# Conditional projection, top-8 routing over 64 experts, bias mix and residual

A Trainium2 kernel in raw Bass, and a series of changes to it.

The kernel takes the 64 batches as 32 pairs through a pipeline of steps: four unrolled steps, a hardware loop of seven trips of four steps, and two closing steps. In step i, pair i is transposed in eight slots (two batches by four 512-column pieces) into the four banks `xt_ps`, split into `xt_hi` by ScalarE and `xt_lo` by VectorE, and contracted with the router over time into `zt_ps`, the last piece's contraction falling in step i+1. Pair i-1 meanwhile goes through logits, softmax and top 8, and pair i-2 is projected into `p_ps`, scaled and added to x by `finish`. The sync engine loads x into the eight-place ring `x_sb` and stores `out_sb`, while GpSimd picks the conditioned weights and forms `x_lo`. All engines are ordered by explicit semaphores whose awaited values are counted from the pair and slot numbers.

## The reference

~~~python
import numpy as np
import jax
import jax.numpy as jnp
def _softmax(x, axis=-1):
    return jax.nn.softmax(x, axis=axis)
def _gelu(x):
    return jax.nn.gelu(x, approximate=True)
def _silu(x):
    return jax.nn.silu(x)
def _sigmoid(x):
    return jax.nn.sigmoid(x)
def _layernorm(x, axis=-1, eps=1e-05):
    m = jnp.mean(x, axis=axis, keepdims=True)
    v = jnp.var(x, axis=axis, keepdims=True)
    return (x - m) / jnp.sqrt(v + eps)
def _scatter_add(tgt, idx, src, axis=0):
    return tgt.at[idx].add(src)
def _segment_sum(src, seg, n):
    return jax.ops.segment_sum(src, seg, n)
kernel_name = 'mk_adaln_ffn_d1_seqx_r2_8be9c0'
def setup_inputs(seed: int=0):
    np.random.seed(seed)
    _w = jnp.asarray
    def _rec_inputs():
        import jax
        import jax.numpy as jnp
        _rk = jax.random.key(seed)
        x = -7.109e-05 + 0.9999 * jax.random.normal(jax.random.fold_in(_rk, 1), (64, 128, 2048), jnp.float32)
        _lenS = 128 - jax.random.randint(jax.random.fold_in(_rk, 7), (64,), 0, max(1, 128 // 4) + 1, jnp.int32)
        _lenS2 = 128 - jax.random.randint(jax.random.fold_in(_rk, 8), (64,), 0, max(1, 128 // 4) + 1, jnp.int32)
        itok_B_0_15 = jax.random.randint(jax.random.fold_in(_rk, 11), (64,), 0, 16, jnp.int32)
        return (x, itok_B_0_15)
    x, itok_B_0_15 = _rec_inputs()
    def _L0_cond_setup():
        import jax, jax.numpy as jnp
        import numpy as np
        B, C, T = (64, 128, 2048)
        S, D = (16, 128)
        key = jax.random.key(seed)
        k1, k2, k3 = jax.random.split(key, 3)
        x = jax.random.normal(k1, (B, C, T), dtype=jnp.float32)
        condition = jax.random.randint(k2, (B,), 0, S, dtype=jnp.int64)
        bound = float(np.sqrt(6.0 / C))
        weights = jax.random.uniform(k3, (S, C, D), dtype=jnp.float32, minval=-bound, maxval=bound)
        return {'x': x, 'condition': condition, 'weights': weights}
    _L0_cond_all = _L0_cond_setup()
    _L0_cond_in = {k: v for k, v in _L0_cond_all.items() if k in ('weights',)}
    del _L0_cond_all
    def _L0_ffn_setup():
        import jax, jax.numpy as jnp
        import numpy as np
        K_TOP = 8
        key = jax.random.key(seed)
        k1, k2, k3 = jax.random.split(key, 3)
        B, S, H, E = (4, 2048, 2048, 64)
        hidden_states = jax.random.normal(k1, (B, S, H), dtype=jnp.float32)
        router_weight = jax.random.normal(k2, (E, H), dtype=jnp.float32)
        router_bias = jnp.zeros((E,), dtype=jnp.float32)
        expert_bias = jax.random.normal(k3, (E, H), dtype=jnp.float32) * 0.1
        return {'hidden_states': hidden_states, 'router_weight': router_weight, 'router_bias': router_bias, 'expert_bias': expert_bias}
    _L0_ffn_all = _L0_ffn_setup()
    _L0_ffn_in = {k: v for k, v in _L0_ffn_all.items() if k in ('router_weight', 'router_bias', 'expert_bias')}
    del _L0_ffn_all
    return {'x': x, 'itok_B_0_15': itok_B_0_15, 'L0_cond_weights': _L0_cond_in['weights'], 'L0_ffn_router_weight': _L0_ffn_in['router_weight'], 'L0_ffn_router_bias': _L0_ffn_in['router_bias'], 'L0_ffn_expert_bias': _L0_ffn_in['expert_bias']}
def reference(x, itok_B_0_15, L0_cond_weights, L0_ffn_router_weight, L0_ffn_router_bias, L0_ffn_expert_bias):
    import jax
    import jax.numpy as jnp
    def _L0_cond_ref(x, condition, weights):
        import jax, jax.numpy as jnp
        import numpy as np
        B, C, T = (64, 128, 2048)
        S, D = (16, 128)
        W = weights[condition]
        return jnp.einsum('bct,bcd->bdt', x, W)
    def _L0_ffn_ref(hidden_states, router_weight, router_bias, expert_bias):
        import jax, jax.numpy as jnp
        import numpy as np
        K_TOP = 8
        B, S, H = hidden_states.shape
        E = router_weight.shape[0]
        T = B * S
        flat = hidden_states.reshape(T, H)
        logits = jnp.einsum('th,eh->te', flat, router_weight) + router_bias
        scores = jax.nn.softmax(logits, axis=-1)
        topk_w, topk_idx = jax.lax.top_k(scores, K_TOP)
        w_sum = topk_w.sum(axis=-1, keepdims=True)
        w_dense = jnp.zeros((T, E), dtype=scores.dtype).at[jnp.arange(T)[:, None], topk_idx].add(topk_w)
        bias_mix = jnp.einsum('te,eh->th', w_dense, expert_bias)
        out = flat * w_sum + bias_mix
        return out.reshape(B, S, H)
    x = x + _L0_ffn_ref(_L0_cond_ref(x, itok_B_0_15, L0_cond_weights), L0_ffn_router_weight, L0_ffn_router_bias, L0_ffn_expert_bias)
    return x
_drawn_inputs = setup_inputs
def setup_inputs(seed=0):
    import zlib
    import numpy as np
    out = dict(_drawn_inputs(seed))
    spreads = {'L0_ffn_router_bias': (0.0, 0.1)}
    factors = {}
    for name, (base, spread) in spreads.items():
        noise = np.random.default_rng([zlib.crc32(name.encode()), seed]).standard_normal(out[name].shape)
        drawn = base * np.exp(spread * noise) if base else spread * noise
        out[name] = jnp.asarray(drawn.astype(out[name].dtype))
    for name, factor in factors.items():
        out[name] = (out[name] * factor).astype(out[name].dtype)
    return out
~~~

## The kernel

This version passes the check below.

~~~python
from contextlib import ExitStack
import concourse.bass as bass
from concourse import mybir
F32 = mybir.dt.float32
F32R = mybir.dt.float32r
I32 = mybir.dt.int32
ALU = mybir.AluOpType
ACT = mybir.ActivationFunctionType
AX = mybir.AxisListType
P = 128
PIECE = 512
LOWEST = -3.0e38
XRING = 8
UNROLL = 4
def adaln_router(nc, x, condition, weights, router_weight, router_bias, expert_bias, out):
    B, C, T = x.shape
    S, _, D = weights.shape
    E = router_weight.shape[0]
    PIECES = T // PIECE
    SLOTS = 2 * PIECES
    BLOCKS = PIECE // P
    TB = T // P
    HALF = T // 2
    PH = PIECES // 2
    LOOPS = B // 2 // UNROLL - 1
    assert C == P and D == P and E == 64 and B % (2 * UNROLL) == 0 and PIECES == 4
    with ExitStack() as ctx:
        def sb(name, shape, dt=F32):
            return ctx.enter_context(nc.sbuf_tensor(name, shape, dt))
        def bank(name):
            return ctx.enter_context(nc.psum_tensor(name, [P, PIECE], F32))
        def sem(name):
            return ctx.enter_context(nc.semaphore(name))
        ident = sb("ident", [P, P])
        cond_sb = sb("cond_sb", [1, B], I32)
        bias_sb = sb("bias_sb", [P, E])
        router_hl = sb("router_hl", [P, TB, 2, E], F32R)
        expert_hl = sb("expert_hl", [P, T], F32R)
        w_all_hl = sb("w_all_hl", [P, 2, S, D], F32R)
        x_sb = sb("x_sb", [P, XRING, T])
        x_hi = sb("x_hi", [P, 2, T], F32R)
        x_lo = sb("x_lo", [P, 2, T], F32R)
        out_sb = sb("out_sb", [P, 2, T])
        w_sb = sb("w_sb", [P, 4, D])
        w_hl = sb("w_hl", [P, 8, 2, D], F32R)
        xt_hi = sb("xt_hi", [P, 2, BLOCKS, 2, P], F32R)
        xt_lo = sb("xt_lo", [P, 2, BLOCKS, 2, P], F32R)
        kept_t_hi = sb("kept_t_hi", [P, 2, 2, P], F32R)
        kept_t_lo = sb("kept_t_lo", [P, 2, 2, P], F32R)
        w_sum = sb("w_sum", [P, 2, 2])
        zt_sb = sb("zt_sb", [P, 2, P])
        z_sb = sb("z_sb", [P, 2, E])
        logits = sb("logits", [P, 2, E])
        rest = sb("rest", [P, 2, E])
        top8 = sb("top8", [P, 2, 8])
        neg_max = sb("neg_max", [P, 2])
        e_all = sb("e_all", [P, 2, E])
        e_rest = sb("e_rest", [P, 2, E])
        e_kept = sb("e_kept", [P, 2, E])
        sums = sb("sums", [P, 2, 2])
        inv_sums = sb("inv_sums", [P, 2, 2])
        kept_twice = sb("kept_twice", [P, 2, 2, E])
        w_all = out_sb[:, 0, :].rearrange("p (s d) -> p s d", s=S)
        expert_sb = out_sb[:, 1, :]
        router_sb = x_sb[0:E, XRING - 1, :]
        xt_ps = [bank(f"xt_ps{i}") for i in range(4)]
        p_ps = [bank(f"p_ps{i}") for i in range(2)]
        zt_ps = bank("zt_ps")
        scores_ps = bank("scores_ps")
        z_ps = scores_ps[:, 0:4 * E]
        logits_ps = scores_ps[:, 4 * E:6 * E]
        kept_t_ps = scores_ps[:, 0:2 * P]
        x_loaded = [sem(f"x_loaded{i}") for i in range(XRING)]
        first_half_loaded = [sem(f"first_half_loaded{i}") for i in range(2)]
        out_stored = [sem(f"out_stored{i}") for i in range(2)]
        router_loaded = sem("router_loaded")
        w_loaded = sem("w_loaded")
        expert_loaded = sem("expert_loaded")
        bias_loaded = sem("bias_loaded")
        cond_loaded = sem("cond_loaded")
        ident_zero = sem("ident_zero")
        ident_ready = sem("ident_ready")
        router_in_ps = sem("router_in_ps")
        router_hi_ready = sem("router_hi_ready")
        router_ready = sem("router_ready")
        expert_hi_ready = sem("expert_hi_ready")
        expert_ready = sem("expert_ready")
        w_all_hi_ready = sem("w_all_hi_ready")
        w_all_ready = sem("w_all_ready")
        x_lo_ready = sem("x_lo_ready")
        xt_in_ps = sem("xt_in_ps")
        xt_hi_ready = sem("xt_hi_ready")
        xt_lo_ready = sem("xt_lo_ready")
        p_ready = sem("p_ready")
        finished = sem("finished")
        routed = sem("routed")
        x_hi_ready = sem("x_hi_ready")
        w_hl_ready = sem("w_hl_ready")
        w_ready = sem("w_ready")
        zt_ready = sem("zt_ready")
        z_in_ps = sem("z_in_ps")
        z_ready = sem("z_ready")
        logits_in_ps = sem("logits_in_ps")
        logits_ready = sem("logits_ready")
        top8_ready = sem("top8_ready")
        rest_ready = sem("rest_ready")
        neg_max_ready = sem("neg_max_ready")
        exp_ready = sem("exp_ready")
        e_kept_ready = sem("e_kept_ready")
        inv_ready = sem("inv_ready")
        kept_ready = sem("kept_ready")
        w_sum_ready = sem("w_sum_ready")
        kept_t_in_ps = sem("kept_t_in_ps")
        kept_t_hi_ready = sem("kept_t_hi_ready")
        kept_t_ready = sem("kept_t_ready")
        def is_loop(m):
            return not isinstance(m, int)
        def wait(eng, s, value):
            if is_loop(value) or value > 0:
                eng.wait_ge(s, value)
        def steps(eng, step):
            for j in range(-UNROLL, 0):
                i = UNROLL + j
                step(0, j, True, i >= 1, i >= 2)
            with eng.Fori(0, LOOPS) as m:
                for j in range(UNROLL):
                    step(m, j, True, True, True)
            step(LOOPS, 0, False, True, True)
            step(LOOPS, 1, False, False, True)
        def first(m, o):
            return not is_loop(m) and 4 * m + o == 0
        def loads(m, o, r):
            return 16 * (m + (2 * o + r) // XRING + 1)
        block = ctx.enter_context(nc.Block())
        @block.sync
        def _(sp):
            def load(m, o, r):
                b = 8 * m + 2 * o + r
                wait(sp, finished, PIECES * (b - XRING + 1))
                place = (2 * o + r) % XRING
                sp.dma_start(x_sb[:, place, :], x[b, :, :]).then_inc(x_loaded[place], 16)
            def store(m, o, r):
                b = 8 * m + 2 * o + r
                for h in range(2):
                    sp.wait_ge(finished, PIECES * b + PH * (h + 1))
                    sp.dma_start(out[b, :, h * HALF:(h + 1) * HALF],
                                 out_sb[:, r, h * HALF:(h + 1) * HALF]).then_inc(out_stored[r], 16)
            sp.dma_start(router_sb, router_weight).then_inc(router_loaded, 16)
            for h, landed in ((0, first_half_loaded), (1, x_loaded)):
                for r in range(2):
                    cols = slice(h * HALF, (h + 1) * HALF)
                    sp.dma_start(x_sb[:, r, cols], x[r, :, cols]).then_inc(landed[r], 16)
            sp.dma_start(cond_sb[:, :], condition).then_inc(cond_loaded, 16)
            sp.dma_start(w_all, weights.rearrange("s c d -> c s d")).then_inc(w_loaded, 16)
            load(0, 1, 0)
            load(0, 1, 1)
            sp.dma_start(bias_sb[:, :], router_bias.to_broadcast([P, E])).then_inc(bias_loaded, 16)
            for r in range(2):
                sp.dma_start(expert_sb[r * E:(r + 1) * E, :], expert_bias).then_inc(expert_loaded, 16)
            load(0, 2, 0)
            load(0, 2, 1)
            sp.wait_ge(router_in_ps, 1)
            for r in range(2):
                load(0, 3, r)
                store(0, 0, r)
            with sp.Fori(0, LOOPS) as m:
                for i in range(UNROLL, 2 * UNROLL):
                    for r in range(2):
                        load(m, i, r)
                        store(m, i - 3, r)
            for o in range(1, UNROLL):
                for r in range(2):
                    store(LOOPS, o, r)
            for s in out_stored:
                sp.wait_ge(s, 16 * B)
        @block.tensor
        def _(pe):
            def transposes(m, o, v):
                r, n = v % 2, v // 2
                if first(m, o) and n == 0:
                    pe.wait_ge(first_half_loaded[r], 16)
                if n == (PH if first(m, o) else 0):
                    pe.wait_ge(x_loaded[(2 * o + r) % XRING], loads(m, o, r))
                wait(pe, xt_lo_ready, SLOTS * (4 * m + o) + v - 3)
                for q in range(BLOCKS):
                    c0 = n * PIECE + q * P
                    last = pe.transpose(xt_ps[v % 4][:, q * P:(q + 1) * P],
                                        x_sb[:, (2 * o + r) % XRING, c0:c0 + P], ident[:, :])
                last.then_inc(xt_in_ps, 1)
            def route(m, o, n):
                i = 4 * m + o
                if n == 0:
                    wait(pe, zt_ready, i)
                pe.wait_ge(xt_lo_ready, SLOTS * i + 2 * n + 2)
                for q in range(BLOCKS):
                    t = n * BLOCKS + q
                    for xt in (xt_hi, xt_lo):
                        last = pe.matmul(zt_ps[:, 0:2 * P],
                                         router_hl[:, t, :, :].rearrange("p a e -> p (a e)"),
                                         xt[:, n % 2, q, :, :].rearrange("p r c -> p (r c)"),
                                         start=(t == 0 and xt is xt_hi),
                                         stop=(t == TB - 1 and xt is xt_lo))
                last.then_inc(routed, 1)
            def turn_z(m, o):
                i = 4 * m + o
                wait(pe, kept_t_ready, i)
                wait(pe, logits_ready, i)
                pe.wait_ge(zt_ready, i + 1)
                for r in range(2):
                    last = pe.transpose(z_ps[:, r * 2 * E:(r + 1) * 2 * E], zt_sb[:, r, :], ident[:, :])
                last.then_inc(z_in_ps, 1)
            def score(m, o):
                i = 4 * m + o
                pe.wait_ge(w_ready, 2 * i + 2)
                pe.wait_ge(z_ready, i + 1)
                for r in range(2):
                    last = pe.matmul(logits_ps[:, r * E:(r + 1) * E], w_sb[:, (2 * o + r) % 4, :],
                                     z_sb[:, r, :], start=True, stop=True)
                last.then_inc(logits_in_ps, 1)
            def turn_kept(m, o):
                i = 4 * m + o
                pe.wait_ge(kept_ready, 2 * i + 2)
                for r in range(2):
                    last = pe.transpose(kept_t_ps[:, r * P:(r + 1) * P],
                                        kept_twice[:, r, :, :].rearrange("p a e -> p (a e)"), ident[:, :])
                last.then_inc(kept_t_in_ps, 1)
            def project(m, o, v):
                r, n = v // PIECES, v % PIECES
                b = 8 * m + 2 * o + r
                pe.wait_ge(x_lo_ready, PIECES * b + n + 1)
                wait(pe, finished, PIECES * b + n - 1)
                acc = p_ps[n % 2][:, :]
                cols = slice(n * PIECE, (n + 1) * PIECE)
                w = w_hl[:, (2 * o + r) % 8, :, :]
                if n == 0:
                    pe.wait_ge(w_hl_ready, b + 1)
                pe.matmul(acc, w[:, 0, :], x_hi[:, r, cols], start=True, stop=False)
                pe.matmul(acc, w[:, 0, :], x_lo[:, r, cols], start=False, stop=False)
                pe.matmul(acc, w[:, 1, :], x_hi[:, r, cols], start=False, stop=False)
                if v == 0:
                    pe.wait_ge(kept_t_ready, 4 * m + o + 1)
                pe.matmul(acc, kept_t_hi[:, o % 2, r, :], expert_hl[:, cols], start=False, stop=False)
                pe.matmul(acc, kept_t_lo[:, o % 2, r, :], expert_hl[:, cols],
                          start=False, stop=True).then_inc(p_ready, 1)
            pe.wait_ge(ident_ready, 1)
            pe.wait_ge(router_loaded, 16)
            for t in range(TB):
                q = t % (TB // 2)
                last = pe.transpose(p_ps[t // (TB // 2)][:, q * E:(q + 1) * E],
                                    router_sb[:, t * P:(t + 1) * P], ident[0:E, 0:E])
            last.then_inc(router_in_ps, 1)
            def step(m, j, new, mid, old):
                i = UNROLL + j
                for v in range(SLOTS):
                    if new:
                        transposes(m, i, v)
                    if mid and v == 3:
                        score(m, i - 1)
                    if mid and v == 7:
                        turn_kept(m, i - 1)
                    if old:
                        if i == 2 and v == 0:
                            pe.wait_ge(expert_ready, 1)
                        project(m, i - 2, v)
                    if mid and v == 1:
                        turn_z(m, i - 1)
                    if mid and v == 0:
                        route(m, i - 1, PIECES - 1)
                    if new and v in ((2, 4, 6) if old else (3, 5, 7)):
                        if i == 0 and v == 3:
                            pe.wait_ge(router_ready, 2)
                        route(m, i, v // 2 - 1)
            steps(pe, step)
        @block.scalar
        def _(act):
            def xt_high(m, o, v):
                r, n = v % 2, v // 2
                i = 4 * m + o
                act.wait_ge(xt_in_ps, SLOTS * i + v + 1)
                wait(act, routed, PIECES * i + n - 1)
                act.copy(xt_hi[:, n % 2, :, r, :],
                         xt_ps[v % 4][:, :].rearrange("p (q c) -> p q c", c=P)).then_inc(xt_hi_ready, 1)
            def x_high(m, o, r, h):
                b = 8 * m + 2 * o + r
                act.wait_ge(x_loaded[(2 * o + r) % XRING], loads(m, o, r))
                wait(act, p_ready, PIECES * (b - 1))
                cols = slice(h * HALF, (h + 1) * HALF)
                act.copy(x_hi[:, r, cols], x_sb[:, (2 * o + r) % XRING, cols]).then_inc(x_hi_ready, 1)
            def zt_copy(m, o):
                i = 4 * m + o
                act.wait_ge(routed, PIECES * (i + 1))
                act.copy(zt_sb[:, :, :], zt_ps[:, 0:2 * P].rearrange("p (r c) -> p r c", r=2)).then_inc(zt_ready, 1)
            def exponentials(m, o):
                i = 4 * m + o
                wait(act, inv_ready, i)
                act.wait_ge(neg_max_ready, i + 1)
                for r in range(2):
                    act.activation(e_all[:, r, :], logits[:, r, :], ACT.Exp, bias=neg_max[:, r:r + 1],
                                   accum_out=sums[:, 1, r:r + 1]).then_inc(exp_ready, 1)
                act.wait_ge(rest_ready, 2 * i + 2)
                for r in range(2):
                    act.activation(e_rest[:, r, :], rest[:, r, :], ACT.Exp,
                                   bias=neg_max[:, r:r + 1]).then_inc(exp_ready, 1)
            def kept_high(m, o):
                i = 4 * m + o
                wait(act, p_ready, SLOTS * (i - 1))
                act.wait_ge(kept_t_in_ps, i + 1)
                act.copy(kept_t_hi[:, o % 2, :, :],
                         kept_t_ps.rearrange("p (r c) -> p r c", r=2)).then_inc(kept_t_hi_ready, 1)
            def norm(m, o):
                i = 4 * m + o
                wait(act, kept_t_in_ps, i)
                act.wait_ge(inv_ready, i + 1)
                for r in range(2):
                    act.mul(kept_twice[:, r, :, :], e_kept[:, r, :].unsqueeze(1).to_broadcast([P, 2, E]),
                            inv_sums[:, 0, r:r + 1]).then_inc(kept_ready, 1)
                wait(act, finished, SLOTS * (i - 1))
                for r in range(2):
                    act.mul(w_sum[:, o % 2, r:r + 1], sums[:, 0, r:r + 1],
                            inv_sums[:, 1, r:r + 1]).then_inc(w_sum_ready, 1)
            act.wait_ge(router_in_ps, 1)
            for g in range(2):
                act.copy(router_hl[:, g * TB // 2:(g + 1) * TB // 2, 0, :],
                         p_ps[g][:, :].rearrange("p (t e) -> p t e", e=E)).then_inc(router_hi_ready, 1)
            def step(m, j, new, mid, old):
                i = UNROLL + j
                for v in range(SLOTS):
                    if i == 0 and v == 7:
                        act.wait_ge(w_loaded, 16)
                        act.copy(w_all_hl[:, 0, :, :], w_all).then_inc(w_all_hi_ready, 1)
                    if i == 1 and v == 4:
                        act.wait_ge(expert_loaded, 32)
                        act.copy(expert_hl[:, :], expert_sb).then_inc(expert_hi_ready, 1)
                    if mid and v == 1:
                        zt_copy(m, i - 1)
                    if new:
                        xt_high(m, i, v)
                    if mid and v == 6:
                        norm(m, i - 1)
                    if mid and v == 7:
                        kept_high(m, i - 1)
                    if old and v in (0, 2):
                        x_high(m, i - 2, 1, v // 2)
                    if mid and v in (5, 6):
                        x_high(m, i - 1, 0, v - 5)
                    if mid and v == 4:
                        exponentials(m, i - 1)
            steps(act, step)
        @block.vector
        def _(dve):
            def xt_low(m, o, v):
                r, n = v % 2, v // 2
                dve.wait_ge(xt_hi_ready, SLOTS * (4 * m + o) + v + 1)
                dve.tensor_tensor(xt_lo[:, n % 2, :, r, :], xt_ps[v % 4][:, :].rearrange("p (q c) -> p q c", c=P),
                                  xt_hi[:, n % 2, :, r, :].bitcast(F32), ALU.subtract).then_inc(xt_lo_ready, 1)
            def z_sum(m, o):
                dve.wait_ge(z_in_ps, 4 * m + o + 1)
                dve.tensor_reduce(z_sb[:, :, :], z_ps.rearrange("p (r a e) -> p r e a", r=2, a=2),
                                  AX.X, ALU.add).then_inc(z_ready, 1)
            def add_bias(m, o):
                i = 4 * m + o
                dve.wait_ge(logits_in_ps, i + 1)
                wait(dve, exp_ready, 4 * i)
                dve.tensor_tensor(logits[:, :, :], logits_ps.rearrange("p (r e) -> p r e", r=2),
                                  bias_sb[:, :].unsqueeze(1).to_broadcast([P, 2, E]),
                                  ALU.add).then_inc(logits_ready, 1)
            def top(m, o):
                for r in range(2):
                    dve.max(top8[:, r, :], logits[:, r, :]).then_inc(top8_ready, 1)
                dve.wait_ge(top8_ready, 2 * (4 * m + o) + 2)
                dve.tensor_scalar(neg_max[:, :], top8[:, :, 0], -1.0, None,
                                  ALU.mult).then_inc(neg_max_ready, 1)
                for r in range(2):
                    dve.match_replace(rest[:, r, :], top8[:, r, :], logits[:, r, :],
                                      LOWEST).then_inc(rest_ready, 1)
            def keep(m, o):
                i = 4 * m + o
                dve.wait_ge(exp_ready, 4 * i + 4)
                for r in range(2):
                    dve.scalar_tensor_tensor(e_kept[:, r, :], e_all[:, r, :], 1.0, e_rest[:, r, :],
                                             ALU.mult, ALU.subtract,
                                             accum_out=sums[:, 0, r:r + 1]).then_inc(e_kept_ready, 1)
                dve.wait_ge(e_kept_ready, 2 * i + 2)
                dve.reciprocal(inv_sums[:, :, :], sums[:, :, :]).then_inc(inv_ready, 1)
            def kept_low(m, o):
                dve.wait_ge(kept_t_hi_ready, 4 * m + o + 1)
                dve.tensor_tensor(kept_t_lo[:, o % 2, :, :],
                                  kept_t_ps.rearrange("p (r c) -> p r c", r=2),
                                  kept_t_hi[:, o % 2, :, :].bitcast(F32), ALU.subtract).then_inc(kept_t_ready, 1)
            def finish(m, o, v):
                r, n = v // PIECES, v % PIECES
                cols = slice(n * PIECE, (n + 1) * PIECE)
                if v == 0:
                    dve.wait_ge(w_sum_ready, 2 * (4 * m + o) + 2)
                if n == 0:
                    wait(dve, out_stored[r], 32 * (4 * m + o))
                dve.wait_ge(p_ready, SLOTS * (4 * m + o) + v + 1)
                dve.scalar_tensor_tensor(out_sb[:, r, cols], p_ps[n % 2][:, :], w_sum[:, o % 2, r:r + 1],
                                         x_sb[:, (2 * o + r) % XRING, cols],
                                         ALU.mult, ALU.add).then_inc(finished, 1)
            for g in range(2):
                dve.wait_ge(router_hi_ready, g + 1)
                dve.tensor_tensor(router_hl[:, g * TB // 2:(g + 1) * TB // 2, 1, :],
                                  p_ps[g][:, :].rearrange("p (t e) -> p t e", e=E),
                                  router_hl[:, g * TB // 2:(g + 1) * TB // 2, 0, :].bitcast(F32),
                                  ALU.subtract).then_inc(router_ready, 1)
            def step(m, j, new, mid, old):
                i = UNROLL + j
                for v in range(SLOTS):
                    if i == 1 and v == 0:
                        dve.wait_ge(w_all_hi_ready, 1)
                        dve.tensor_tensor(w_all_hl[:, 1, :, :], w_all, w_all_hl[:, 0, :, :].bitcast(F32),
                                          ALU.subtract).then_inc(w_all_ready, 1)
                    if i == 1 and v == 5:
                        dve.wait_ge(expert_hi_ready, 1)
                        dve.tensor_tensor(expert_hl[E:2 * E, :], expert_sb[E:2 * E, :],
                                          expert_hl[E:2 * E, :].bitcast(F32),
                                          ALU.subtract).then_inc(expert_ready, 1)
                    if new:
                        xt_low(m, i, v)
                    if mid and v == 7:
                        kept_low(m, i - 1)
                    if mid and v == 2:
                        z_sum(m, i - 1)
                    if mid and v == 3:
                        if i == 1:
                            dve.wait_ge(bias_loaded, 16)
                        add_bias(m, i - 1)
                        dve.wait_ge(logits_ready, 4 * m + i)
                    if mid and v == 5:
                        keep(m, i - 1)
                    if old:
                        if i == 2 and v == 0:
                            dve.wait_ge(w_all_ready, 1)
                            dve.wait_ge(expert_ready, 1)
                        finish(m, i - 2, v)
                    if mid and v == 3:
                        top(m, i - 1)
            steps(dve, step)
        @block.gpsimd
        def _(pool):
            pool.memset(ident[:, :], 0.0).then_inc(ident_zero, 1)
            pool.wait_ge(ident_zero, 1)
            pool.affine_select(out=ident[:, :], in_=ident[:, :], compare_op=ALU.not_equal, fill=1.0, base=0,
                               pattern=[[-1, P]], channel_multiplier=1).then_inc(ident_ready, 1)
            pool.wait_ge(cond_loaded, 16)
            pool.wait_ge(w_all_ready, 1)
            def pick_weights(m, o, r):
                b = 8 * m + 2 * o + r
                w = w_hl[:, (2 * o + r) % 8, :, :]
                wait(pool, p_ready, PIECES * (b - 7))
                s = pool.value_load(cond_sb[0:1, bass.ds(b, 1)], min_val=0, max_val=S - 1)
                pool.tensor_copy(w, w_all_hl[:, :, bass.ds(s, 1), :].rearrange("p h a d -> p h (a d)")
                                 .bitcast(F32)).then_inc(w_hl_ready, 1)
                pool.wait_ge(w_hl_ready, b + 1)
                wait(pool, logits_in_ps, 4 * m + o - 1)
                pool.tensor_tensor(w_sb[:, (2 * o + r) % 4, :], w[:, 0, :].bitcast(F32),
                                   w[:, 1, :].bitcast(F32), ALU.add).then_inc(w_ready, 1)
            def x_low(m, o, r):
                b = 8 * m + 2 * o + r
                for n in range(PIECES):
                    cols = slice(n * PIECE, (n + 1) * PIECE)
                    if n % PH == 0:
                        pool.wait_ge(x_hi_ready, 2 * b + n // PH + 1)
                    pool.tensor_tensor(x_lo[:, r, cols], x_sb[:, (2 * o + r) % XRING, cols],
                                       x_hi[:, r, cols].bitcast(F32), ALU.subtract).then_inc(x_lo_ready, 1)
            def step(m, j, new, mid, old):
                i = UNROLL + j
                if old:
                    x_low(m, i - 2, 1)
                if new:
                    for r in range(2):
                        pick_weights(m, i, r)
                if mid:
                    x_low(m, i - 1, 0)
            steps(pool, step)
_INS = ["x", "itok_B_0_15", "L0_cond_weights", "L0_ffn_router_weight", "L0_ffn_router_bias", "L0_ffn_expert_bias"]
def kernel(**inputs):
    import numpy as np
    import concourse.bacc as bacc
    from concourse.bass_utils import run_bass_kernel_spmd
    nc = bacc.Bacc("TRN2", target_bir_lowering=False, num_devices=1)
    arrays, aps = {}, []
    for name in _INS:
        a = np.ascontiguousarray(inputs[name])
        if a.ndim == 1:
            a = a.reshape(1, -1)
        arrays[name] = a
        aps.append(nc.dram_tensor(name, a.shape, mybir.dt.from_np(a.dtype), kind="ExternalInput").ap())
    shape = inputs["x"].shape
    aps.append(nc.dram_tensor("out", shape, F32, kind="ExternalOutput").ap())
    adaln_router(nc, *aps)
    r = run_bass_kernel_spmd(nc, [arrays], core_ids=[0])
    return r.results[0]["out"]
~~~

## The check

Each version is built for the chip and then run in the instruction-level simulator with its race detector on. The run must end, and the outputs must be finite and agree with the reference within bounds. A version can fail by a data race (a PSUM bank conflict among them), a semaphore race, a deadlock, NaN or inf, wrong values, a read of memory that it has not written, or a refusal by the build. The simulator fills memory that was never written with NaN and refuses most reads of bytes that still belong to an earlier tile.

## Change 1, to the kernel above

This one passes the check and is taken as given; a later change starts from it.

~~~diff
--- before.py
+++ after.py
@@ -22,6 +22,9 @@
     TB = T // P
     HALF = T // 2
     PH = PIECES // 2
+    PLAIN = PIECES - 1
+    RUN = P
+    GROUPS = C // 32
     LOOPS = B // 2 // UNROLL - 1
     assert C == P and D == P and E == 64 and B % (2 * UNROLL) == 0 and PIECES == 4
     with ExitStack() as ctx:
@@ -38,6 +41,7 @@
         expert_hl = sb("expert_hl", [P, T], F32R)
         w_all_hl = sb("w_all_hl", [P, 2, S, D], F32R)
         x_sb = sb("x_sb", [P, XRING, T])
+        x_turn = sb("x_turn", [P, 2, 2, GROUPS, RUN])
         x_hi = sb("x_hi", [P, 2, T], F32R)
         x_lo = sb("x_lo", [P, 2, T], F32R)
         out_sb = sb("out_sb", [P, 2, T])
~~~

## Change 2, on top of change 1

~~~diff
--- before.py
+++ after.py
@@ -12,6 +12,7 @@
 LOWEST = -3.0e38
 XRING = 8
 UNROLL = 4
+TURNED = 1
 def adaln_router(nc, x, condition, weights, router_weight, router_bias, expert_bias, out):
     B, C, T = x.shape
     S, _, D = weights.shape
@@ -76,6 +77,7 @@
         kept_t_ps = scores_ps[:, 0:2 * P]
         x_loaded = [sem(f"x_loaded{i}") for i in range(XRING)]
         first_half_loaded = [sem(f"first_half_loaded{i}") for i in range(2)]
+        x_turn_loaded = [sem(f"x_turn_loaded{i}") for i in range(2)]
         out_stored = [sem(f"out_stored{i}") for i in range(2)]
         router_loaded = sem("router_loaded")
         w_loaded = sem("w_loaded")
@@ -93,6 +95,7 @@
         w_all_ready = sem("w_all_ready")
         x_lo_ready = sem("x_lo_ready")
         xt_in_ps = sem("xt_in_ps")
+        relaid_in_ps = sem("relaid_in_ps")
         xt_hi_ready = sem("xt_hi_ready")
         xt_lo_ready = sem("xt_lo_ready")
         p_ready = sem("p_ready")
@@ -149,28 +152,44 @@
                     sp.wait_ge(finished, PIECES * b + PH * (h + 1))
                     sp.dma_start(out[b, :, h * HALF:(h + 1) * HALF],
                                  out_sb[:, r, h * HALF:(h + 1) * HALF]).then_inc(out_stored[r], 16)
+            x_pairs = x.rearrange("(i r) (g c) t -> i c (r g) t", r=2, c=32)
+            def load_turned(m, o):
+                i = 4 * m + o
+                wait(sp, relaid_in_ps, 2 * (i - 1))
+                for a in range(GROUPS):
+                    t0 = TURNED * PIECE + a * RUN
+                    sp.dma_start(x_turn[32 * a:32 * (a + 1), o % 2, :, :, :].rearrange("p r g s -> p (r g) s"),
+                                 x_pairs[i, :, :, t0:t0 + RUN]).then_inc(x_turn_loaded[o % 2], 16)
             sp.dma_start(router_sb, router_weight).then_inc(router_loaded, 16)
             for h, landed in ((0, first_half_loaded), (1, x_loaded)):
                 for r in range(2):
                     cols = slice(h * HALF, (h + 1) * HALF)
                     sp.dma_start(x_sb[:, r, cols], x[r, :, cols]).then_inc(landed[r], 16)
+                if h == 0:
+                    load_turned(0, 0)
             sp.dma_start(cond_sb[:, :], condition).then_inc(cond_loaded, 16)
             sp.dma_start(w_all, weights.rearrange("s c d -> c s d")).then_inc(w_loaded, 16)
             load(0, 1, 0)
             load(0, 1, 1)
+            load_turned(0, 1)
             sp.dma_start(bias_sb[:, :], router_bias.to_broadcast([P, E])).then_inc(bias_loaded, 16)
             for r in range(2):
                 sp.dma_start(expert_sb[r * E:(r + 1) * E, :], expert_bias).then_inc(expert_loaded, 16)
             load(0, 2, 0)
             load(0, 2, 1)
+            load_turned(0, 2)
             sp.wait_ge(router_in_ps, 1)
             for r in range(2):
                 load(0, 3, r)
+                if r == 0:
+                    load_turned(0, 3)
                 store(0, 0, r)
             with sp.Fori(0, LOOPS) as m:
                 for i in range(UNROLL, 2 * UNROLL):
                     for r in range(2):
                         load(m, i, r)
+                        if r == 0:
+                            load_turned(m, i)
                         store(m, i - 3, r)
             for o in range(1, UNROLL):
                 for r in range(2):
@@ -181,6 +200,8 @@
         def _(pe):
             def transposes(m, o, v):
                 r, n = v % 2, v // 2
+                if n == TURNED:
+                    return
                 if first(m, o) and n == 0:
                     pe.wait_ge(first_half_loaded[r], 16)
                 if n == (PH if first(m, o) else 0):
@@ -250,8 +271,12 @@
             pe.wait_ge(router_loaded, 16)
             for t in range(TB):
                 q = t % (TB // 2)
-                last = pe.transpose(p_ps[t // (TB // 2)][:, q * E:(q + 1) * E],
-                                    router_sb[:, t * P:(t + 1) * P], ident[0:E, 0:E])
+                if t // BLOCKS == TURNED:
+                    block_of_router = router_sb[:, TURNED * PIECE:(TURNED + 1) * PIECE].rearrange(
+                        "e (k j) -> e j k", k=P)[:, t % BLOCKS, :]
+                else:
+                    block_of_router = router_sb[:, t * P:(t + 1) * P]
+                last = pe.transpose(p_ps[t // (TB // 2)][:, q * E:(q + 1) * E], block_of_router, ident[0:E, 0:E])
             last.then_inc(router_in_ps, 1)
             def step(m, j, new, mid, old):
                 i = UNROLL + j
@@ -280,7 +305,10 @@
             def xt_high(m, o, v):
                 r, n = v % 2, v // 2
                 i = 4 * m + o
-                act.wait_ge(xt_in_ps, SLOTS * i + v + 1)
+                if n == TURNED:
+                    act.wait_ge(relaid_in_ps, 2 * i + v - 2 * TURNED + 1)
+                else:
+                    act.wait_ge(xt_in_ps, 2 * PLAIN * i + (v if n < TURNED else v - 2) + 1)
                 wait(act, routed, PIECES * i + n - 1)
                 act.copy(xt_hi[:, n % 2, :, r, :],
                          xt_ps[v % 4][:, :].rearrange("p (q c) -> p q c", c=P)).then_inc(xt_hi_ready, 1)
@@ -357,6 +385,15 @@
                 dve.wait_ge(xt_hi_ready, SLOTS * (4 * m + o) + v + 1)
                 dve.tensor_tensor(xt_lo[:, n % 2, :, r, :], xt_ps[v % 4][:, :].rearrange("p (q c) -> p q c", c=P),
                                   xt_hi[:, n % 2, :, r, :].bitcast(F32), ALU.subtract).then_inc(xt_lo_ready, 1)
+            def relay(m, o, v):
+                r = v % 2
+                i = 4 * m + o
+                if v == 2 * TURNED:
+                    dve.wait_ge(x_turn_loaded[o % 2], 16 * GROUPS * (2 * m + o // 2 + 1))
+                wait(dve, xt_lo_ready, SLOTS * i + v - 3)
+                dve.transpose(xt_ps[v % 4][:, :].rearrange("p (q g c) -> p q g c", g=GROUPS, c=32),
+                              x_turn[:, o % 2, r, :, :].rearrange("p g (c q) -> p q g c", c=32)
+                              ).then_inc(relaid_in_ps, 1)
             def z_sum(m, o):
                 dve.wait_ge(z_in_ps, 4 * m + o + 1)
                 dve.tensor_reduce(z_sb[:, :, :], z_ps.rearrange("p (r a e) -> p r e a", r=2, a=2),
@@ -440,6 +477,8 @@
                         finish(m, i - 2, v)
                     if mid and v == 3:
                         top(m, i - 1)
+                    if new and (v + 2) // 2 == TURNED:
+                        relay(m, i, v + 2)
             steps(dve, step)
         @block.gpsimd
         def _(pool):
~~~

The change loads the second piece of each batch into `x_turn` and has VectorE transpose it into `xt_ps` in 32×32 blocks instead of TensorE. Two things are to be checked: whether each `load_turned` into a half of `x_turn` starts only after the `relay` calls reading that half, and whether `relay` and `block_of_router` assign the same time index to each partition and block.

`load_turned(m, o)` fills one half of `x_turn` for pair i=4m+o, and `relay` reads that half for slots 2 and 3, adding 1 to `relaid_in_ps` each time. The half's earlier readers belong to pair i-2, whose second increment makes the count 2(i-2)+2, the awaited `2 * (i - 1)`. `relay` in turn awaits 64 per load over the i//2+1 loads into its half. Pairs 0 and 1 await nothing, and pairs 2 and 3 await the relays of pairs 0 and 1, which use only DMAs issued earlier. From pair 4 on, the `load` just before already awaits a `finished` from v = 3 of step i-2, which VectorE reaches after those relays. Each half is therefore read out before it is refilled.

Partition 32a+c of `x_turn` holds times 512+128a+s. VectorE transposes in 32×32 blocks, as the Trainium skill's page "VectorE: DVE Perf Modes" states. With s=4c+q the view puts time 512+128a+4k+q on partition 32a+k of block q, which is 512+4p+q on partition p. The router view by `(k j)` puts column 512+4k+j on partition k of block j, the same time. `xt_high` awaits two counts of `relaid_in_ps` and six of `xt_in_ps` per pair, as many as are given.

Verdict: it passes the check.

Result: the version passed the check.

## Change 3, on top of change 2

~~~diff
--- before.py
+++ after.py
@@ -12,7 +12,7 @@
 LOWEST = -3.0e38
 XRING = 8
 UNROLL = 4
-TURNED = 1
+RELAID = 1
 def adaln_router(nc, x, condition, weights, router_weight, router_bias, expert_bias, out):
     B, C, T = x.shape
     S, _, D = weights.shape
@@ -23,8 +23,8 @@
     TB = T // P
     HALF = T // 2
     PH = PIECES // 2
-    PLAIN = PIECES - 1
-    RUN = P
+    PLAIN = PIECES - RELAID
+    RUN = RELAID * P
     GROUPS = C // 32
     LOOPS = B // 2 // UNROLL - 1
     assert C == P and D == P and E == 64 and B % (2 * UNROLL) == 0 and PIECES == 4
@@ -155,18 +155,18 @@
             x_pairs = x.rearrange("(i r) (g c) t -> i c (r g) t", r=2, c=32)
             def load_turned(m, o):
                 i = 4 * m + o
-                wait(sp, relaid_in_ps, 2 * (i - 1))
+                wait(sp, relaid_in_ps, 2 * RELAID * (i - 1))
                 for a in range(GROUPS):
-                    t0 = TURNED * PIECE + a * RUN
+                    t0 = PLAIN * PIECE + a * RUN
                     sp.dma_start(x_turn[32 * a:32 * (a + 1), o % 2, :, :, :].rearrange("p r g s -> p (r g) s"),
                                  x_pairs[i, :, :, t0:t0 + RUN]).then_inc(x_turn_loaded[o % 2], 16)
             sp.dma_start(router_sb, router_weight).then_inc(router_loaded, 16)
             for h, landed in ((0, first_half_loaded), (1, x_loaded)):
+                if h == 1:
+                    load_turned(0, 0)
                 for r in range(2):
                     cols = slice(h * HALF, (h + 1) * HALF)
                     sp.dma_start(x_sb[:, r, cols], x[r, :, cols]).then_inc(landed[r], 16)
-                if h == 0:
-                    load_turned(0, 0)
             sp.dma_start(cond_sb[:, :], condition).then_inc(cond_loaded, 16)
             sp.dma_start(w_all, weights.rearrange("s c d -> c s d")).then_inc(w_loaded, 16)
             load(0, 1, 0)
@@ -200,7 +200,7 @@
         def _(pe):
             def transposes(m, o, v):
                 r, n = v % 2, v // 2
-                if n == TURNED:
+                if n >= PLAIN:
                     return
                 if first(m, o) and n == 0:
                     pe.wait_ge(first_half_loaded[r], 16)
@@ -271,11 +271,11 @@
             pe.wait_ge(router_loaded, 16)
             for t in range(TB):
                 q = t % (TB // 2)
-                if t // BLOCKS == TURNED:
-                    block_of_router = router_sb[:, TURNED * PIECE:(TURNED + 1) * PIECE].rearrange(
-                        "e (k j) -> e j k", k=P)[:, t % BLOCKS, :]
+                if t < PLAIN * BLOCKS:
+                    block_of_router = router_sb[:, t * P:(t + 1) * P]
                 else:
-                    block_of_router = router_sb[:, t * P:(t + 1) * P]
+                    j = t - PLAIN * BLOCKS
+                    block_of_router = router_sb[:, PLAIN * PIECE:T].rearrange("e (k j) -> e j k", k=P)[:, j, :]
                 last = pe.transpose(p_ps[t // (TB // 2)][:, q * E:(q + 1) * E], block_of_router, ident[0:E, 0:E])
             last.then_inc(router_in_ps, 1)
             def step(m, j, new, mid, old):
@@ -305,10 +305,10 @@
             def xt_high(m, o, v):
                 r, n = v % 2, v // 2
                 i = 4 * m + o
-                if n == TURNED:
-                    act.wait_ge(relaid_in_ps, 2 * i + v - 2 * TURNED + 1)
+                if n < PLAIN:
+                    act.wait_ge(xt_in_ps, 2 * PLAIN * i + v + 1)
                 else:
-                    act.wait_ge(xt_in_ps, 2 * PLAIN * i + (v if n < TURNED else v - 2) + 1)
+                    act.wait_ge(relaid_in_ps, 2 * RELAID * i + v - 2 * PLAIN + 1)
                 wait(act, routed, PIECES * i + n - 1)
                 act.copy(xt_hi[:, n % 2, :, r, :],
                          xt_ps[v % 4][:, :].rearrange("p (q c) -> p q c", c=P)).then_inc(xt_hi_ready, 1)
@@ -386,13 +386,14 @@
                 dve.tensor_tensor(xt_lo[:, n % 2, :, r, :], xt_ps[v % 4][:, :].rearrange("p (q c) -> p q c", c=P),
                                   xt_hi[:, n % 2, :, r, :].bitcast(F32), ALU.subtract).then_inc(xt_lo_ready, 1)
             def relay(m, o, v):
-                r = v % 2
-                i = 4 * m + o
-                if v == 2 * TURNED:
+                r, k = v % 2, v // 2 - PLAIN
+                i = 4 * m + o
+                if v == 2 * PLAIN:
                     dve.wait_ge(x_turn_loaded[o % 2], 16 * GROUPS * (2 * m + o // 2 + 1))
                 wait(dve, xt_lo_ready, SLOTS * i + v - 3)
                 dve.transpose(xt_ps[v % 4][:, :].rearrange("p (q g c) -> p q g c", g=GROUPS, c=32),
-                              x_turn[:, o % 2, r, :, :].rearrange("p g (c q) -> p q g c", c=32)
+                              x_turn[:, o % 2, r, :, :].rearrange("p g (c q) -> p q g c", c=32)[
+                                  :, k * BLOCKS:(k + 1) * BLOCKS, :, :]
                               ).then_inc(relaid_in_ps, 1)
             def z_sum(m, o):
                 dve.wait_ge(z_in_ps, 4 * m + o + 1)
@@ -477,7 +478,7 @@
                         finish(m, i - 2, v)
                     if mid and v == 3:
                         top(m, i - 1)
-                    if new and (v + 2) // 2 == TURNED:
+                    if new and 2 * PLAIN <= v + 2 < SLOTS:
                         relay(m, i, v + 2)
             steps(dve, step)
         @block.gpsimd
~~~

The change moves the VectorE-transposed piece from the second to the last of each batch, with `RELAID` at 1 and the counts restated through `PLAIN`. Two things are to be checked: whether `load_turned`'s wait on `relaid_in_ps` can always be met with `relay` now later in the step, and whether the bank `xt_ps[v % 4]` is free when `relay` or `transposes` writes it.

`relay` now serves slots 6 and 7, at v = 4 and 5 of step i, and `load_turned` for pair i awaits 2(i-1), met by pair i-2 in step i-2. Pairs 0 and 1 await nothing. Pair 2 needs step 0 up to v = 5 and pair 3 needs step 1 up to there; all that those steps load is issued earlier on the queue. From pair 4 on, the queue has already passed `store` of pair i-4, whose last `finished` comes at v = 7 of step i-2, behind those relays. Every wait can be met.

Slot v uses bank v % 4, last held by slot v-4. Both writers await `SLOTS * i + v - 3` on `xt_lo_ready`, the count of that slot's `xt_low`; for slot 6 it is 8i+3, from slot 2. That `xt_low` follows `xt_high` through `xt_hi_ready`, and `xt_high` follows the writer through `xt_in_ps`, 6i+v+1, or `relaid_in_ps`, 2i+v-5. The bank is free of its readers. Router columns 1536+4k+j match the relayed times 1536+4p+q.

Verdict: it passes the check.

Result: the version passed the check.

## Change 4, on top of change 2

~~~diff
--- before.py
+++ after.py
@@ -12,7 +12,7 @@
 LOWEST = -3.0e38
 XRING = 8
 UNROLL = 4
-TURNED = 1
+RELAID = 2
 def adaln_router(nc, x, condition, weights, router_weight, router_bias, expert_bias, out):
     B, C, T = x.shape
     S, _, D = weights.shape
@@ -23,8 +23,8 @@
     TB = T // P
     HALF = T // 2
     PH = PIECES // 2
-    PLAIN = PIECES - 1
-    RUN = P
+    PLAIN = PIECES - RELAID
+    RUN = RELAID * P
     GROUPS = C // 32
     LOOPS = B // 2 // UNROLL - 1
     assert C == P and D == P and E == 64 and B % (2 * UNROLL) == 0 and PIECES == 4
@@ -155,18 +155,18 @@
             x_pairs = x.rearrange("(i r) (g c) t -> i c (r g) t", r=2, c=32)
             def load_turned(m, o):
                 i = 4 * m + o
-                wait(sp, relaid_in_ps, 2 * (i - 1))
+                wait(sp, relaid_in_ps, 2 * RELAID * (i - 1))
                 for a in range(GROUPS):
-                    t0 = TURNED * PIECE + a * RUN
+                    t0 = PLAIN * PIECE + a * RUN
                     sp.dma_start(x_turn[32 * a:32 * (a + 1), o % 2, :, :, :].rearrange("p r g s -> p (r g) s"),
                                  x_pairs[i, :, :, t0:t0 + RUN]).then_inc(x_turn_loaded[o % 2], 16)
             sp.dma_start(router_sb, router_weight).then_inc(router_loaded, 16)
             for h, landed in ((0, first_half_loaded), (1, x_loaded)):
+                if h == 1:
+                    load_turned(0, 0)
                 for r in range(2):
                     cols = slice(h * HALF, (h + 1) * HALF)
                     sp.dma_start(x_sb[:, r, cols], x[r, :, cols]).then_inc(landed[r], 16)
-                if h == 0:
-                    load_turned(0, 0)
             sp.dma_start(cond_sb[:, :], condition).then_inc(cond_loaded, 16)
             sp.dma_start(w_all, weights.rearrange("s c d -> c s d")).then_inc(w_loaded, 16)
             load(0, 1, 0)
@@ -200,7 +200,7 @@
         def _(pe):
             def transposes(m, o, v):
                 r, n = v % 2, v // 2
-                if n == TURNED:
+                if n >= PLAIN:
                     return
                 if first(m, o) and n == 0:
                     pe.wait_ge(first_half_loaded[r], 16)
@@ -271,11 +271,12 @@
             pe.wait_ge(router_loaded, 16)
             for t in range(TB):
                 q = t % (TB // 2)
-                if t // BLOCKS == TURNED:
-                    block_of_router = router_sb[:, TURNED * PIECE:(TURNED + 1) * PIECE].rearrange(
-                        "e (k j) -> e j k", k=P)[:, t % BLOCKS, :]
+                if t < PLAIN * BLOCKS:
+                    block_of_router = router_sb[:, t * P:(t + 1) * P]
                 else:
-                    block_of_router = router_sb[:, t * P:(t + 1) * P]
+                    j = t - PLAIN * BLOCKS
+                    block_of_router = router_sb[:, PLAIN * PIECE:T].rearrange(
+                        "e (a j k) -> e j a k", a=GROUPS, k=32)[:, j, :, :]
                 last = pe.transpose(p_ps[t // (TB // 2)][:, q * E:(q + 1) * E], block_of_router, ident[0:E, 0:E])
             last.then_inc(router_in_ps, 1)
             def step(m, j, new, mid, old):
@@ -305,10 +306,10 @@
             def xt_high(m, o, v):
                 r, n = v % 2, v // 2
                 i = 4 * m + o
-                if n == TURNED:
-                    act.wait_ge(relaid_in_ps, 2 * i + v - 2 * TURNED + 1)
+                if n < PLAIN:
+                    act.wait_ge(xt_in_ps, 2 * PLAIN * i + v + 1)
                 else:
-                    act.wait_ge(xt_in_ps, 2 * PLAIN * i + (v if n < TURNED else v - 2) + 1)
+                    act.wait_ge(relaid_in_ps, 2 * RELAID * i + v - 2 * PLAIN + 1)
                 wait(act, routed, PIECES * i + n - 1)
                 act.copy(xt_hi[:, n % 2, :, r, :],
                          xt_ps[v % 4][:, :].rearrange("p (q c) -> p q c", c=P)).then_inc(xt_hi_ready, 1)
@@ -386,13 +387,13 @@
                 dve.tensor_tensor(xt_lo[:, n % 2, :, r, :], xt_ps[v % 4][:, :].rearrange("p (q c) -> p q c", c=P),
                                   xt_hi[:, n % 2, :, r, :].bitcast(F32), ALU.subtract).then_inc(xt_lo_ready, 1)
             def relay(m, o, v):
-                r = v % 2
-                i = 4 * m + o
-                if v == 2 * TURNED:
+                r, k = v % 2, v // 2 - PLAIN
+                i = 4 * m + o
+                if v == 2 * PLAIN:
                     dve.wait_ge(x_turn_loaded[o % 2], 16 * GROUPS * (2 * m + o // 2 + 1))
                 wait(dve, xt_lo_ready, SLOTS * i + v - 3)
                 dve.transpose(xt_ps[v % 4][:, :].rearrange("p (q g c) -> p q g c", g=GROUPS, c=32),
-                              x_turn[:, o % 2, r, :, :].rearrange("p g (c q) -> p q g c", c=32)
+                              x_turn[:, o % 2, r, :, k * P:(k + 1) * P].rearrange("p g (q c) -> p q g c", c=32)
                               ).then_inc(relaid_in_ps, 1)
             def z_sum(m, o):
                 dve.wait_ge(z_in_ps, 4 * m + o + 1)
@@ -477,7 +478,7 @@
                         finish(m, i - 2, v)
                     if mid and v == 3:
                         top(m, i - 1)
-                    if new and (v + 2) // 2 == TURNED:
+                    if new and 2 * PLAIN <= v + 2 < SLOTS:
                         relay(m, i, v + 2)
             steps(dve, step)
         @block.gpsimd
~~~

The change has VectorE transpose the last two pieces of each batch, reading `x_turn` in runs of 32 consecutive columns and regrouping the router's columns by `(a j k)`. Two things are to be checked: whether `pe.transpose` of the `[:, j, :, :]` view puts router columns on the partitions where `relay` puts the same times, and whether `relaid_in_ps` counts four per pair at every wait.

Partition 32a+c of `x_turn` holds times from 1024+256a on. `relay` cuts columns `k * P:(k + 1) * P` by `(q c)`, which puts time 1024+256a+128k+32q+c on partition 32a+c of block 4k+q. The router view by `(a j k)`, with 4, 8 and 32 members, takes column 1024+256a+32j+k, the same time for block j=4k+q.

The order agrees, but the pattern's shape does not. `pe.transpose` computes `in.T @ identity`, so `block_of_router` is lhsT, the stationary operand on the Trainium skill's page "TensorE: Matmul & The Clock Gate". That is a [K, M] pattern: 64 partitions by 128 columns at one step. Here 32 columns lie at step 1 and the next run starts 256 further on. As 32 × 1 is not 256, a and k do not merge, and two free dimensions remain, first at t = 8.

`relay` serves slots 4 to 7, four increments per pair; `load_turned` awaits 4(i-1) and `xt_high` awaits 4i+v-3, so these counts hold. The router's `pe.transpose` is refused while the kernel is being built.

Verdict: the build refuses it.

Result: the version was refused by the build.

~~~text
AssertionError: matmul: the stationary operand (lhsT) lowers to [[16384, 64], [256, 4], [1, 32]], which must be a [K, M] pattern with exactly one free dimension (got 3 dims including the partition dim); slice or rearrange lhsT so its free dims merge (the compiler back end: "RHS AP can only have one free dimension")
  line 536, in kernel: adaln_router(nc, *aps)
  line 199, in adaln_router: @block.tensor
  line 280, in _: last = pe.transpose(p_ps[t // (TB // 2)][:, q * E:(q + 1) * E], block_of_router, ident[0:E, 0:E])
~~~

## Change 5, on top of change 2

~~~diff
--- before.py
+++ after.py
@@ -12,7 +12,7 @@
 LOWEST = -3.0e38
 XRING = 8
 UNROLL = 4
-TURNED = 1
+RELAID = 2
 def adaln_router(nc, x, condition, weights, router_weight, router_bias, expert_bias, out):
     B, C, T = x.shape
     S, _, D = weights.shape
@@ -23,8 +23,8 @@
     TB = T // P
     HALF = T // 2
     PH = PIECES // 2
-    PLAIN = PIECES - 1
-    RUN = P
+    PLAIN = PIECES - RELAID
+    RUN = RELAID * P
     GROUPS = C // 32
     LOOPS = B // 2 // UNROLL - 1
     assert C == P and D == P and E == 64 and B % (2 * UNROLL) == 0 and PIECES == 4
@@ -155,18 +155,18 @@
             x_pairs = x.rearrange("(i r) (g c) t -> i c (r g) t", r=2, c=32)
             def load_turned(m, o):
                 i = 4 * m + o
-                wait(sp, relaid_in_ps, 2 * (i - 1))
+                wait(sp, relaid_in_ps, 2 * RELAID * (i - 1))
                 for a in range(GROUPS):
-                    t0 = TURNED * PIECE + a * RUN
+                    t0 = PLAIN * PIECE + a * RUN
                     sp.dma_start(x_turn[32 * a:32 * (a + 1), o % 2, :, :, :].rearrange("p r g s -> p (r g) s"),
                                  x_pairs[i, :, :, t0:t0 + RUN]).then_inc(x_turn_loaded[o % 2], 16)
             sp.dma_start(router_sb, router_weight).then_inc(router_loaded, 16)
             for h, landed in ((0, first_half_loaded), (1, x_loaded)):
+                if h == 1:
+                    load_turned(0, 0)
                 for r in range(2):
                     cols = slice(h * HALF, (h + 1) * HALF)
                     sp.dma_start(x_sb[:, r, cols], x[r, :, cols]).then_inc(landed[r], 16)
-                if h == 0:
-                    load_turned(0, 0)
             sp.dma_start(cond_sb[:, :], condition).then_inc(cond_loaded, 16)
             sp.dma_start(w_all, weights.rearrange("s c d -> c s d")).then_inc(w_loaded, 16)
             load(0, 1, 0)
@@ -200,7 +200,7 @@
         def _(pe):
             def transposes(m, o, v):
                 r, n = v % 2, v // 2
-                if n == TURNED:
+                if n >= PLAIN:
                     return
                 if first(m, o) and n == 0:
                     pe.wait_ge(first_half_loaded[r], 16)
@@ -271,11 +271,11 @@
             pe.wait_ge(router_loaded, 16)
             for t in range(TB):
                 q = t % (TB // 2)
-                if t // BLOCKS == TURNED:
-                    block_of_router = router_sb[:, TURNED * PIECE:(TURNED + 1) * PIECE].rearrange(
-                        "e (k j) -> e j k", k=P)[:, t % BLOCKS, :]
+                if t < PLAIN * BLOCKS:
+                    block_of_router = router_sb[:, t * P:(t + 1) * P]
                 else:
-                    block_of_router = router_sb[:, t * P:(t + 1) * P]
+                    j = t - PLAIN * BLOCKS
+                    block_of_router = router_sb[:, PLAIN * PIECE:T].rearrange("e (k j) -> e j k", k=P)[:, j, :]
                 last = pe.transpose(p_ps[t // (TB // 2)][:, q * E:(q + 1) * E], block_of_router, ident[0:E, 0:E])
             last.then_inc(router_in_ps, 1)
             def step(m, j, new, mid, old):
@@ -305,10 +305,10 @@
             def xt_high(m, o, v):
                 r, n = v % 2, v // 2
                 i = 4 * m + o
-                if n == TURNED:
-                    act.wait_ge(relaid_in_ps, 2 * i + v - 2 * TURNED + 1)
+                if n < PLAIN:
+                    act.wait_ge(xt_in_ps, 2 * PLAIN * i + v + 1)
                 else:
-                    act.wait_ge(xt_in_ps, 2 * PLAIN * i + (v if n < TURNED else v - 2) + 1)
+                    act.wait_ge(relaid_in_ps, 2 * RELAID * i + v - 2 * PLAIN + 1)
                 wait(act, routed, PIECES * i + n - 1)
                 act.copy(xt_hi[:, n % 2, :, r, :],
                          xt_ps[v % 4][:, :].rearrange("p (q c) -> p q c", c=P)).then_inc(xt_hi_ready, 1)
@@ -386,13 +386,14 @@
                 dve.tensor_tensor(xt_lo[:, n % 2, :, r, :], xt_ps[v % 4][:, :].rearrange("p (q c) -> p q c", c=P),
                                   xt_hi[:, n % 2, :, r, :].bitcast(F32), ALU.subtract).then_inc(xt_lo_ready, 1)
             def relay(m, o, v):
-                r = v % 2
-                i = 4 * m + o
-                if v == 2 * TURNED:
+                r, k = v % 2, v // 2 - PLAIN
+                i = 4 * m + o
+                if v == 2 * PLAIN:
                     dve.wait_ge(x_turn_loaded[o % 2], 16 * GROUPS * (2 * m + o // 2 + 1))
                 wait(dve, xt_lo_ready, SLOTS * i + v - 3)
                 dve.transpose(xt_ps[v % 4][:, :].rearrange("p (q g c) -> p q g c", g=GROUPS, c=32),
-                              x_turn[:, o % 2, r, :, :].rearrange("p g (c q) -> p q g c", c=32)
+                              x_turn[:, o % 2, r, :, :].rearrange("p g (c q) -> p q g c", c=32)[
+                                  :, k * BLOCKS:(k + 1) * BLOCKS, :, :]
                               ).then_inc(relaid_in_ps, 1)
             def z_sum(m, o):
                 dve.wait_ge(z_in_ps, 4 * m + o + 1)
@@ -477,7 +478,7 @@
                         finish(m, i - 2, v)
                     if mid and v == 3:
                         top(m, i - 1)
-                    if new and (v + 2) // 2 == TURNED:
+                    if new and 2 * PLAIN <= v + 2 < SLOTS:
                         relay(m, i, v + 2)
             steps(dve, step)
         @block.gpsimd
~~~

The change has VectorE transpose the last two pieces of each batch, taking `x_turn` columns at a stride of eight and the router's columns by `(k j)`. Two things are to be checked: whether block `j` of the router and `relay`'s slice `k * BLOCKS:(k + 1) * BLOCKS` name the same times on each partition, and whether x's second half is awaited by all its readers when `transposes` skips it.

Partition 32a+c of `x_turn` holds times 1024+256a+s, and the view by `(c q)` with c = 32 gives s=8c+q. After the block transpose, partition p of block q holds time 1024+8p+q, and the slices 0:4 and 4:8 serve pieces 2 and 3. The router view by `(k j)` puts column 1024+8k+j on partition k, with j=t-8 from 0 to 7, and `route` takes t=4n+q. Both sides name the same times, and one column step of 8 describes each router block.

For pair 0 `transposes` returns before its wait on `x_loaded`, but it reads only columns 0 to 1023, awaited through `first_half_loaded`. Of the readers of the second half, `x_high` awaits `x_loaded` itself, `x_low` follows by `x_hi_ready`, and `finish` follows by `x_lo_ready` and `p_ready`. The relayed columns come from `x_turn`, awaited by `x_turn_loaded`.

`relay` adds four per pair: `load_turned` awaits 4(i-1), and `xt_high` awaits 4i+v-3. For v below 4 it awaits 4i+v+1 on `xt_in_ps`, which also rises by four.

Verdict: it passes the check.

Result: the version passed the check.

## Change 6, on top of change 2

~~~diff
--- before.py
+++ after.py
@@ -12,7 +12,7 @@
 LOWEST = -3.0e38
 XRING = 8
 UNROLL = 4
-TURNED = 1
+RELAID = 2
 def adaln_router(nc, x, condition, weights, router_weight, router_bias, expert_bias, out):
     B, C, T = x.shape
     S, _, D = weights.shape
@@ -23,8 +23,8 @@
     TB = T // P
     HALF = T // 2
     PH = PIECES // 2
-    PLAIN = PIECES - 1
-    RUN = P
+    PLAIN = PIECES - RELAID
+    RUN = RELAID * P
     GROUPS = C // 32
     LOOPS = B // 2 // UNROLL - 1
     assert C == P and D == P and E == 64 and B % (2 * UNROLL) == 0 and PIECES == 4
@@ -155,18 +155,18 @@
             x_pairs = x.rearrange("(i r) (g c) t -> i c (r g) t", r=2, c=32)
             def load_turned(m, o):
                 i = 4 * m + o
-                wait(sp, relaid_in_ps, 2 * (i - 1))
+                wait(sp, relaid_in_ps, 2 * RELAID * (i - 1))
                 for a in range(GROUPS):
-                    t0 = TURNED * PIECE + a * RUN
+                    t0 = PLAIN * PIECE + a * RUN
                     sp.dma_start(x_turn[32 * a:32 * (a + 1), o % 2, :, :, :].rearrange("p r g s -> p (r g) s"),
                                  x_pairs[i, :, :, t0:t0 + RUN]).then_inc(x_turn_loaded[o % 2], 16)
             sp.dma_start(router_sb, router_weight).then_inc(router_loaded, 16)
             for h, landed in ((0, first_half_loaded), (1, x_loaded)):
+                if h == 1:
+                    load_turned(0, 0)
                 for r in range(2):
                     cols = slice(h * HALF, (h + 1) * HALF)
                     sp.dma_start(x_sb[:, r, cols], x[r, :, cols]).then_inc(landed[r], 16)
-                if h == 0:
-                    load_turned(0, 0)
             sp.dma_start(cond_sb[:, :], condition).then_inc(cond_loaded, 16)
             sp.dma_start(w_all, weights.rearrange("s c d -> c s d")).then_inc(w_loaded, 16)
             load(0, 1, 0)
@@ -200,7 +200,7 @@
         def _(pe):
             def transposes(m, o, v):
                 r, n = v % 2, v // 2
-                if n == TURNED:
+                if n >= PLAIN:
                     return
                 if first(m, o) and n == 0:
                     pe.wait_ge(first_half_loaded[r], 16)
@@ -271,11 +271,12 @@
             pe.wait_ge(router_loaded, 16)
             for t in range(TB):
                 q = t % (TB // 2)
-                if t // BLOCKS == TURNED:
-                    block_of_router = router_sb[:, TURNED * PIECE:(TURNED + 1) * PIECE].rearrange(
-                        "e (k j) -> e j k", k=P)[:, t % BLOCKS, :]
+                if t < PLAIN * BLOCKS:
+                    block_of_router = router_sb[:, t * P:(t + 1) * P]
                 else:
-                    block_of_router = router_sb[:, t * P:(t + 1) * P]
+                    j = t - PLAIN * BLOCKS
+                    block_of_router = router_sb[:, PLAIN * PIECE:T].rearrange(
+                        "e (a j k) -> e j a k", a=GROUPS, k=32)[:, j, :, :]
                 last = pe.transpose(p_ps[t // (TB // 2)][:, q * E:(q + 1) * E], block_of_router, ident[0:E, 0:E])
             last.then_inc(router_in_ps, 1)
             def step(m, j, new, mid, old):
@@ -305,10 +306,10 @@
             def xt_high(m, o, v):
                 r, n = v % 2, v // 2
                 i = 4 * m + o
-                if n == TURNED:
-                    act.wait_ge(relaid_in_ps, 2 * i + v - 2 * TURNED + 1)
+                if n < PLAIN:
+                    act.wait_ge(xt_in_ps, 2 * PLAIN * i + v + 1)
                 else:
-                    act.wait_ge(xt_in_ps, 2 * PLAIN * i + (v if n < TURNED else v - 2) + 1)
+                    act.wait_ge(relaid_in_ps, 2 * RELAID * i + v - 2 * PLAIN + 1)
                 wait(act, routed, PIECES * i + n - 1)
                 act.copy(xt_hi[:, n % 2, :, r, :],
                          xt_ps[v % 4][:, :].rearrange("p (q c) -> p q c", c=P)).then_inc(xt_hi_ready, 1)
@@ -386,13 +387,14 @@
                 dve.tensor_tensor(xt_lo[:, n % 2, :, r, :], xt_ps[v % 4][:, :].rearrange("p (q c) -> p q c", c=P),
                                   xt_hi[:, n % 2, :, r, :].bitcast(F32), ALU.subtract).then_inc(xt_lo_ready, 1)
             def relay(m, o, v):
-                r = v % 2
-                i = 4 * m + o
-                if v == 2 * TURNED:
+                r, k = v % 2, v // 2 - PLAIN
+                i = 4 * m + o
+                if v == 2 * PLAIN:
                     dve.wait_ge(x_turn_loaded[o % 2], 16 * GROUPS * (2 * m + o // 2 + 1))
                 wait(dve, xt_lo_ready, SLOTS * i + v - 3)
                 dve.transpose(xt_ps[v % 4][:, :].rearrange("p (q g c) -> p q g c", g=GROUPS, c=32),
-                              x_turn[:, o % 2, r, :, :].rearrange("p g (c q) -> p q g c", c=32)
+                              x_turn[:, o % 2, r, :, :].rearrange("p g (c q) -> p q g c", c=32)[
+                                  :, k * BLOCKS:(k + 1) * BLOCKS, :, :]
                               ).then_inc(relaid_in_ps, 1)
             def z_sum(m, o):
                 dve.wait_ge(z_in_ps, 4 * m + o + 1)
@@ -477,7 +479,7 @@
                         finish(m, i - 2, v)
                     if mid and v == 3:
                         top(m, i - 1)
-                    if new and (v + 2) // 2 == TURNED:
+                    if new and 2 * PLAIN <= v + 2 < SLOTS:
                         relay(m, i, v + 2)
             steps(dve, step)
         @block.gpsimd
~~~

The change has VectorE transpose the last two pieces of each batch, with `x_turn` viewed by `(c q)` and the router's columns by `(a j k)`. Two things are to be checked: whether the `relaid_in_ps` waits in `load_turned` and `xt_high` match four increments per pair, and whether `relay` and `block_of_router` put the same time index on each partition of each block.

`relay` runs for slots 4 to 7, so `relaid_in_ps` rises by four per pair. `load_turned` awaits 4(i-1), reached when pair i-2 is relaid, and `xt_high` awaits 4i+v-3, which is 4i+1 to 4i+4. These waits match the increments.

`relay` views `x_turn` by `(c q)`, so s=8c+q and partition p of block q carries time 1024+8p+q. `block_of_router` is cut by `(a j k)`: column 1024+256a+32j+k goes to partition 32a+k. In block 0, partition 1 gets time 1032 from `relay` and column 1025 from the router, so the contraction would pair wrong columns.

That fault needs a run to show. Before any run, `pe.transpose` takes `block_of_router` as its stationary operand, 64 partitions by 128 columns that must lie at one step. The view gives 32 columns at step 1 and starts a new run every 256. As 32 × 1 is not 256, a and k do not merge, and two free dimensions stand where one is allowed. The block at t = 8 is the first of this form, and the build refuses it.

Verdict: the build refuses it.

Result: the version was refused by the build.

~~~text
AssertionError: matmul: the stationary operand (lhsT) lowers to [[16384, 64], [256, 4], [1, 32]], which must be a [K, M] pattern with exactly one free dimension (got 3 dims including the partition dim); slice or rearrange lhsT so its free dims merge (the compiler back end: "RHS AP can only have one free dimension")
  line 537, in kernel: adaln_router(nc, *aps)
  line 199, in adaln_router: @block.tensor
  line 280, in _: last = pe.transpose(p_ps[t // (TB // 2)][:, q * E:(q + 1) * E], block_of_router, ident[0:E, 0:E])
~~~

## Change 7, on top of change 2

~~~diff
--- before.py
+++ after.py
@@ -271,12 +271,8 @@
             pe.wait_ge(router_loaded, 16)
             for t in range(TB):
                 q = t % (TB // 2)
-                if t // BLOCKS == TURNED:
-                    block_of_router = router_sb[:, TURNED * PIECE:(TURNED + 1) * PIECE].rearrange(
-                        "e (k j) -> e j k", k=P)[:, t % BLOCKS, :]
-                else:
-                    block_of_router = router_sb[:, t * P:(t + 1) * P]
-                last = pe.transpose(p_ps[t // (TB // 2)][:, q * E:(q + 1) * E], block_of_router, ident[0:E, 0:E])
+                last = pe.transpose(p_ps[t // (TB // 2)][:, q * E:(q + 1) * E],
+                                    router_sb[:, t * P:(t + 1) * P], ident[0:E, 0:E])
             last.then_inc(router_in_ps, 1)
             def step(m, j, new, mid, old):
                 i = UNROLL + j
@@ -305,10 +301,7 @@
             def xt_high(m, o, v):
                 r, n = v % 2, v // 2
                 i = 4 * m + o
-                if n == TURNED:
-                    act.wait_ge(relaid_in_ps, 2 * i + v - 2 * TURNED + 1)
-                else:
-                    act.wait_ge(xt_in_ps, 2 * PLAIN * i + (v if n < TURNED else v - 2) + 1)
+                act.wait_ge(xt_in_ps, SLOTS * i + v + 1)
                 wait(act, routed, PIECES * i + n - 1)
                 act.copy(xt_hi[:, n % 2, :, r, :],
                          xt_ps[v % 4][:, :].rearrange("p (q c) -> p q c", c=P)).then_inc(xt_hi_ready, 1)
~~~

The change returns the router's set-up transposes to contiguous column blocks and has `xt_high` wait on `xt_in_ps` alone, at `SLOTS * i + v + 1`, for every piece. Two things are to be checked: whether `xt_in_ps` reaches each value `xt_high` awaits given the increments in `transposes`, and whether the router's contiguous blocks follow the time order that `relay` writes to `xt_ps`.

`transposes` returns at `n == TURNED`, so slots 2 and 3 add nothing to `xt_in_ps`: TensorE adds six per pair, while `xt_high` awaits up to 8i+8. In pair 0 the value 4 awaited for slot 3 comes from slot 5. Before it TensorE has awaited `xt_lo_ready` only up to 2, in `route` and in slot 5 itself, which is the `xt_low` of slot 1. `relay` of slot 3 stands behind that `xt_low` in VectorE's queue, and ScalarE no longer awaits `relaid_in_ps`. So ScalarE's copy out of `xt_ps[3]` is unordered with VectorE's write of that bank, a collision by the Trainium skill's page "PSUM — Partial Sum Buffer".

Slot 7 would also hang: it awaits 8, given by pair 1's slot 1, which TensorE issues only after `route` of pair 0's piece 3 has awaited slot 7's `xt_low`.

`relay` puts time 512+4p+q on partition p of block q, whereas the contiguous router block holds 512+128q+p, so the values would be wrong too. Slot 3's copy precedes slot 7 and any output, so the race is met first.

Verdict: it fails with a data race.

Result: the version failed with a data race.

~~~text
PsumBankConflict: PSUM bank conflict (core 0): Activation READ(xt_ps3) and the earlier DVE WRITE(xt_ps3) both use PSUM bank 3, partitions 0-31, and nothing orders them: the earlier instruction is DVE instruction #6 and engine Activation is only synchronized with DVE instructions through #5. Two engines may not access one 2048-byte PSUM bank within the same 32-partition quadrant at the same time, reads included and whether or not their bytes overlap (here partitions 0-127 on DVE and 0-127 on Activation): the bank is one single-ported RAM per partition and the hardware does not arbitrate. On trn2 the NEFF runs to completion and NRT reports TRAINIUM_NC_ERROR_TYPE_PSUM_COLLISION (NRT_EXEC_COMPLETED_WITH_ERR, code 1004), a colliding read can return corrupted data and a colliding Activation or DVE write is mostly dropped; measured for every pairing of a PE write, an Activation read or write and a DVE read or write in one block, clean across quadrants and across banks. Order the two with a semaphore wait, or put them on different banks. (neuron-cc's scheduler fences such pairs, in a pass concourse does not run; Tile serializes the accesses to each PSUM bank.)
[cut]
~~~
